# A change to a kernel

A Trainium2 kernel in raw Bass. Each change is traced through the code before it is run; then its result is given, and at the end why.

## The inputs

From the reference program:

~~~python
kernel_name = 'mk_adaln_d2_jaxref_r8_19e8a1'
~~~

The reference program's inputs, by name, type and shape:

~~~text
L0_attn_x: float32 [1, 2048, 128]
L0_attn_ln_w: float32 [4, 128]
L0_attn_ln_b: float32 [4, 128]
L0_attn_log_dt: float32 [4, 128]
L0_attn_A_re_log: float32 [4, 128, 32]
L0_attn_A_im: float32 [4, 128, 32]
L0_attn_C_re: float32 [4, 128, 32]
L0_attn_C_im: float32 [4, 128, 32]
L0_attn_D_skip: float32 [4, 128]
L0_attn_W_out: float32 [4, 256, 128]
L0_attn_b_out: float32 [4, 256]
L0_ffn_P_w: float32 [64, 128]
L0_ffn_U1: float32 [12, 64]
L0_ffn_U2: float32 [12, 64]
L0_ffn_U3: float32 [12, 64]
L0_ffn_W1: float32 [12, 512, 128]
L0_ffn_W2: float32 [12, 128, 512]
L0_ffn_b2: float32 [12, 128]
L0_c: float32 [1, 128]
L0_wmod: float32 [128, 768]
L1_attn_Wq: float32 [128, 128]
L1_attn_Wf: float32 [128, 128]
L1_attn_Wi: float32 [128, 128]
L1_attn_Wo: float32 [128, 128]
L1_ffn_wqkv: float32 [2, 128, 1536]
L1_ffn_q_scale: float32 [2, 64]
L1_ffn_k_scale: float32 [2, 64]
L1_ffn_wo: float32 [2, 512, 128]
L1_ffn_ln_g: float32 [2, 128]
L1_ffn_ln_b: float32 [2, 128]
L1_ffn_w1: float32 [2, 128, 682]
L1_ffn_b1: float32 [2, 682]
L1_ffn_w2: float32 [2, 341, 128]
L1_ffn_b2: float32 [2, 128]
L1_c: float32 [1, 128]
L1_wmod: float32 [128, 768]
~~~

## The kernel

This version passes the check below. Parts that the changes do not touch are left out, as marked.

~~~python
import math
from contextlib import ExitStack
import numpy as np
import concourse.bass as bass
from concourse import mybir
STAGE = "full"
F32 = mybir.dt.float32
F32R = mybir.dt.float32r
ALU = mybir.AluOpType
ACT = mybir.ActivationFunctionType
AX = mybir.AxisListType
P = 128
N_TOK = 2048
TILES = N_TOK // P
BLOCKS = N_TOK // 512
EPS_LN = 1e-5
S4_LAYERS = 4
MODES = 32
GROUPS = P // MODES
HG = P // GROUPS
CHUNK = 64
# ... lines 22 to 31 left out
PIECES = 4
# ... lines 33 to 38 left out
DEPTH, HEADS, HEAD_DIM, WINDOW = 2, 8, 64, 64
# ... lines 40 to 44 left out
def rotary_tables():
    half = np.arange(0, HEAD_DIM, 2, dtype=np.float32)
# ... lines 47 to 51 left out
    scale = base[None, :] ** power[:, None]
# ... lines 53 to 84 left out
def program(nc, dram, out, stage):
    ctx = ExitStack()
    with ctx:
        sems = {}
        def sem(name):
            if name not in sems:
                sems[name] = ctx.enter_context(nc.semaphore(name))
            return sems[name]
        KEPT, MAIN, ARENA = 4608, 32768, 53000
        kept = ctx.enter_context(nc.sbuf_tensor("kept", [P, KEPT], F32))
        with nc.sbuf_tensor("main", [P, MAIN], F32) as main:
# ... lines 96 to 106 left out
        bank = [ctx.enter_context(nc.psum_tensor(f"bank{i}", [P, 512], F32)) for i in range(8)]
# ... lines 108 to 120 left out
        def keep(*dims, parts=P):
            n = int(np.prod(dims))
            for start, end, tensor in stretches:
                if top[0] < end < top[0] + n:
                    top[0] = end
            at = top[0]
            top[0] += n
            return carve(at, *dims, parts=parts)
# ... lines 129 to 131 left out
        hT = keep(N_TOK)
        ident = keep(P)
# ... lines 134 to 136 left out
        mod = keep(12)
        one_plus = keep(12)
# ... lines 139 to 141 left out
        neg_half = keep(TILES)
        stats = keep(TILES, 6)
        mean_var = keep(TILES, 2)
# ... lines 145 to 151 stand in the diff
        tp = keep(P, CHUNK)
        wmod_sb = tp.rearrange("p a b -> p (a b)")[:, 0:2 * 768].rearrange("p (a b) -> p a b", a=2)
        back = keep(HG, 2, P, parts=CHUNK)
        pow_re = keep(HG, CHUNK)
        pow_im = keep(HG, CHUNK)
        k_re = keep(HG, CHUNK)
        k_im = keep(HG, CHUNK)
        b_re, b_im = (k_re.rearrange("p a b -> p (a b)")[:, i * HG * CHUNKS:(i + 1) * HG * CHUNKS].rearrange("p (h c) -> p h c", c=CHUNKS) for i in (0, 1))
        s_a, s_b = (k_im.rearrange("p a b -> p (a b)")[:, i * HG * CHUNKS:(i + 1) * HG * CHUNKS].rearrange("p (h c) -> p h c", c=CHUNKS) for i in (0, 1))
        z_tok = keep(TILES, P)
# ... lines 162 to 209 left out
        moe_norm = keep(TILES, P)
# ... lines 211 to 221 left out
        gla_norm = keep(TILES, P)
# ... lines 223 to 254 left out
        ff_norm = carve(at_heads, TILES, P)
# ... lines 256 to 275 left out
        LN_A, LN_B, LN_C, LN_D = 0, 1 + S4_LAYERS, 2 + S4_LAYERS, 3 + S4_LAYERS
        LN_S4, LN_FF = 1, 4 + S4_LAYERS
        def going_back(n):
            return n if isinstance(n, int) and n == LN_A else n - S4_LAYERS
        def ln_pe_tokens(pe, src, written=None, base=0):
            for b in range(BLOCKS):
                if written is not None:
                    pe.wait_ge(sem(written), base + b + 1)
                for t in range(4):
                    c = 4 * b + t
                    last = nc.tensor.transpose(bank[b][:, t * P:(t + 1) * P], src[:, c * P:(c + 1) * P], ident)
# ... lines 287 to 324 stand in the diff
                                     bias=bias, scale=scale).then_inc(sem(out_name), 1)
        CLOSE, FAR = slice(0, NEAR), slice(NEAR, N_EXP)
# ... lines 327 to 341 left out
        def s4_dve_powers(dve, chain, G):
# ... lines 343 to 382 left out
            V.tensor_tensor(c2_im, s5, s6, ALU.add).then_inc(sem("s4_coef"), 1)
            dve.wait_ge(sem("s4_coef"), G + 1)
            V.tensor_tensor(four(pow_re), hi(anc_re), lo(anc_re), ALU.mult)
            link(V.tensor_tensor(four(k_re), hi(anc_im), lo(anc_im), ALU.mult))
            V.tensor_tensor(pow_re, pow_re, k_re, ALU.subtract).then_inc(sem("s4_pow_re"), 1)
            dve.wait_ge(sem("s4_pow_re"), G + 1)
            V.tensor_tensor(k_re, pow_re, c2_re.unsqueeze(2).to_broadcast([P, HG, CHUNK]), ALU.mult).then_inc(sem("s4_k_re"), 1)
        def s4_dve_layer(dve, chain, L, more):
            V = nc.vector
            link = chain.link
            if more:
# ... lines 394 to 407 stand in the diff
                    last = V.scalar_tensor_tensor(zu[0:CHUNK, :, 2 * c + half], z_tok[r, c, :], rstd[r, c:c + 1],
                                                  ln_wb[r, 1, :], ALU.mult, ALU.add)
# ... lines 410 to 412 left out
            for k in range(PIECES):
                dve.wait_ge(sem("s4_in_ps"), L * PIECES + k + 1)
# ... lines 415 to 441 left out
            dve.wait_ge(sem("s4_y"), L * PIECES + PIECES)
            V.transpose(yT, glu_sig).then_inc(sem("s4_yT"), 1)
            for b in range(BLOCKS):
                dve.wait_ge(sem("s4_sig"), L * BLOCKS + b + 1)
                sl = slice(512 * b, 512 * b + 512)
                link(V.scalar_tensor_tensor(glu_sig[:, sl], bank[4 + 2 * (b % 2)][:, :], b_out[:, 0:1],
                                            glu_sig[:, sl], ALU.add, ALU.mult))
# ... lines 449 to 477 stand in the diff
                        last = T.matmul(bank[k][32 * g:32 * g + 32, 2 * MODES * (hh % PIECE):2 * MODES * (hh % PIECE + 1)],
                                        zu[0:CHUNK, HG * g + hh, :], back[:, hh, :, 32 * g:32 * g + 32], start=True, stop=True)
                last.then_inc(sem("s4_in_ps"), 1)
# ... lines 481 to 487 stand in the diff
                        last = T.matmul(bank[4 + k][32 * g:32 * g + 32, CHUNK * (hh % PIECE):CHUNK * (hh % PIECE + 1)],
                                        zu[:, HG * g + hh, :], tp[:, HG * g + hh, :], start=True, stop=True)
                last.then_inc(sem("s4_y_ps"), 1)
            pe.wait_ge(sem("s4_y_ps"), (L + 1) * PIECES)
            pe.sem_inc(sem("s4_tp_free"), 1)
            pe.wait_ge(sem("s4_yT"), L + 1)
            for b in range(BLOCKS):
                if b >= 2:
                    pe.wait_ge(sem("s4_h"), L * BLOCKS + b - 1)
# ... lines 497 to 500 left out
        def s4_act_magnitudes(act, G):
            A = nc.scalar
            act.wait_ge(sem("s4_prm_in"), G * 16 + 16)
            A.activation(exps, prm[:, 0:2, :], ACT.Exp).then_inc(sem("s4_exps"), 1)
# ... lines 505 to 507 left out
            A.activation(mag, mag, ACT.Exp).then_inc(sem("s4_mag"), 1)
        def s4_act_decay(act, G):
            nc.scalar.activation(r_chunk, dta[:, 0, :], ACT.Exp, scale=float(CHUNK)).then_inc(sem("s4_mag"), 1)
        def s4_act_sines(act, G, which, done):
            A = nc.scalar
            act.wait_ge(sem("s4_theta"), G + 1)
            A.activation(sn[:, :, which], theta[:, :, which], ACT.Sin)
            A.activation(turns[:, :, which], theta[:, :, which], ACT.Sin, scale=0.5).then_inc(sem(done), 1)
            act.wait_ge(sem(done), G * 3 + 1)
            A.activation(theta[:, :, which], turns[:, :, which], ACT.Square).then_inc(sem(done), 1)
            act.wait_ge(sem(done), G * 3 + 2)
            A.activation(cosn[:, :, which], theta[:, :, which], ACT.Copy, scale=-2.0, bias=1.0).then_inc(sem(done), 1)
        def s4_act_layer(act, L, more):
# ... lines 521 to 535 stand in the diff
            if more:
                s4_act_sines(act, L + 1, CLOSE, "s4_sin")
# ... lines 538 to 540 left out
            for k in range(PIECES):
                act.wait_ge(sem("s4_y_ps"), L * PIECES + k + 1)
                A.activation(y_act.rearrange("p i h -> p h i")[:, PIECE * k:PIECE * (k + 1), :],
                             bank[4 + k][:, :].rearrange("p (h i) -> p h i", i=CHUNK)[:, :, ::-1],
                             ACT.Gelu_apprx_tanh).then_inc(sem("s4_y"), 1)
            act.wait_ge(sem("s4_yT"), L + 1)
            for b in range(BLOCKS):
                act.wait_ge(sem("s4_glu_ps"), L * BLOCKS + b + 1)
                A.activation(glu_sig[:, 512 * b:512 * b + 512], bank[5 + 2 * (b % 2)][:, :],
                             ACT.Sigmoid, bias=b_out[:, 1:2]).then_inc(sem("s4_sig"), 1)
        def s4_pool_powers(pool, chain, G):
            G_ = nc.gpsimd
# ... lines 553 to 555 left out
            G_.tensor_tensor(pow_im, pow_im, k_im, ALU.add).then_inc(sem("s4_pow_im"), 1)
            pool.wait_ge(sem("s4_coef"), G + 1)
            pool.wait_ge(sem("s4_pow_im"), G + 1)
            G_.tensor_tensor(k_im, pow_im, small[9].unsqueeze(2).to_broadcast([P, HG, CHUNK]), ALU.mult).then_inc(sem("s4_k_im"), 1)
# ... lines 560 to 565 left out
            G_.tensor_tensor(g_re, phi_c, c2r, ALU.mult)
            G_.tensor_tensor(g_im, phi_c, c2i, ALU.mult)
            G_.tensor_tensor(g_x, phi_s, c2i, ALU.mult)
            chain.link(G_.tensor_tensor(g_y, phi_s, c2r, ALU.mult))
            G_.tensor_tensor(g_re, g_re, g_x, ALU.subtract)
            G_.tensor_tensor(g_im, g_im, g_y, ALU.add).then_inc(sem("s4_phases"), 1)
        def s4_pool_angles(pool, chain, G):
            G_ = nc.gpsimd
# ... lines 574 to 580 stand in the diff
            link(G_.tensor_scalar(turns, theta, 1.0 / (2 * math.pi), MAGIC, ALU.mult, ALU.add))
            G_.tensor_scalar(turns, turns, MAGIC, None, ALU.subtract).then_inc(sem("s4_turns"), 1)
# ... lines 583 to 586 left out
        def s4_sp_layer(sp, L, first, more):
            whole = (lambda x: x) if isinstance(L, int) else sp.snap
# ... lines 589 to 595 stand in the diff
                sp.dma_start(prm, dram["prm"][L + 1]).then_inc(sem("s4_prm_in"), 16)
            if not first:
                sp.wait_ge(sem("s4_h"), h)
                turn()
            for dst, name in ((skip, "skip"), (ln_wb, "ln_wb"), (w_out, "w_out"), (b_out, "b_out")):
                sp.dma_start(dst, dram[name][L]).then_inc(sem("s4_layer_in"), 16)
            for name in ("s4_tp_free", "s4_pow_re", "s4_pow_im"):
                sp.wait_ge(sem(name), one)
                turn()
# ... lines 605 to 608 left out
            sp.wait_ge(sem("s4_k_rows"), rows)
            turn()
            sp.dma_start(k_pad[:, 0:CHUNK].rearrange("(g h) m -> g h m", g=GROUPS), k_rows).then_inc(sem("s4_k_out"), 16)
            sp.wait_ge(sem("s4_k_out"), k_out)
            turn()
            for g in range(GROUPS):
                src = bass.AP(tensor=k_pad.tensor, offset=g * HG * 2 * CHUNK, ap=[[1, CHUNK], [2 * CHUNK, HG], [1, CHUNK]])
                sp.dma_start(tp[0:CHUNK, HG * g:HG * (g + 1), :], src).then_inc(sem("s4_toep_in"), 16)
            sp.wait_ge(sem("s4_u"), one)
            turn()
            for ri, src in ((0, u_re), (1, u_im)):
                for g in range(GROUPS):
                    at = CHUNK + MODES * ri
# ... lines 622 to 628 stand in the diff
            act.wait_ge(sem("moe_shifted"), 1)
            A.activation(weight, logit, ACT.Exp).then_inc(sem("moe_exp"), 1)
            act.wait_ge(sem("moe_w2_in"), 16)
            for e in range(EXPERTS):
                A.activation(w2_high_s[:, e], w2_low[:, e], ACT.Copy).then_inc(sem("moe_w2_high"), 1)
            def high(b, e):
                act.wait_ge(sem("moe_raw"), b * EXPERTS + e + 1)
                A.activation(x_high_s[:, e % AHEAD, :], x_low[:, e % AHEAD, :], ACT.Copy).then_inc(sem("moe_x_high"), 1)
            def block_of_tokens(b, more):
                for e in range(AHEAD, EXPERTS):
                    high(b, e)
                for m in range(HID_CHUNKS):
                    act.wait_ge(sem("moe_h"), b * HID_CHUNKS + m + 1)
                    A.activation(hid_low[:, m, :], bank[m][:, :], ACT.Gelu)
                    A.activation(hid_high_s[:, m, :], bank[m][:, :], ACT.Gelu).then_inc(sem("moe_hid_high"), 1)
# ... lines 644 to 651 left out
        def moe_dve(dve, link):
# ... lines 653 to 663 left out
            half = TILES // 2
# ... lines 665 to 677 left out
            link(V.tensor_scalar(room, room, -1.0, float(TOP), ALU.mult, ALU.add))
            link(V.tensor_tensor(g3(ranks), g3(ranks), room.unsqueeze(2).to_broadcast(wide), ALU.is_le))
            link(V.tensor_tensor(equal, equal, ranks, ALU.mult))
            link(V.tensor_tensor(above, above, equal, ALU.add))
            dve.wait_ge(sem("moe_exp"), 1)
            link(V.tensor_tensor(weight, weight, above, ALU.mult))
            link(V.tensor_reduce(total, g3(weight), AX.X, ALU.add))
            link(V.reciprocal(total, total))
            V.tensor_tensor(g3(weight), g3(weight), total.unsqueeze(2).to_broadcast(wide), ALU.mult).then_inc(sem("moe_weight"), 1)
# ... lines 687 to 693 stand in the diff
                dve.sem_inc(sem(name), n)
            def raw(b, e):
# ... lines 696 to 700 left out
                cols = slice(512 * b, 512 * b + 512) if isinstance(b, int) else bass.ts(b, 512)
                V.tensor_tensor(x_low[:, e % AHEAD, :], hT[:, cols], share1[:, e, :], ALU.mult).then_inc(sem("moe_raw"), 1)
# ... lines 703 to 706 left out
            def block_of_tokens(b, more):
# ... lines 708 to 712 left out
                dve.sem_inc(sem("moe_share_free1"), 1)
# ... lines 714 to 732 left out
                dve.sem_inc(sem("moe_share_free2"), 1)
# ... lines 734 to 737 left out
                V.scalar_tensor_tensor(xT[:, cols], y_acc, gate[:, 5:6], xT[:, cols],
                                       ALU.mult, ALU.add).then_inc(sem("moe_x"), 1)
# ... lines 740 to 749 left out
        def moe_pe(pe):
            T = nc.tensor
            pe.wait_ge(sem("x_s4"), BLOCKS)
            ln_pe_tokens(pe, xT)
# ... lines 754 to 760 stand in the diff
                pe.wait_ge(sem("moe_addr"), c // 4 + 1)
                last = T.matmul(bank[4 + c // half][:, 36 * (c % half):36 * (c % half) + 36],
                                addr[:, c * P:(c + 1) * P], u_sb, start=True, stop=True)
                if c % half == half - 1:
                    last.then_inc(sem("moe_logit_ps"), 1)
            pe.wait_ge(sem("moe_weight"), 1)
            for c in range(TILES):
                last = T.transpose(bank[c // 4][0:36, (c % 4) * P:(c % 4 + 1) * P], weight[:, c, :], ident)
# ... lines 769 to 776 left out
            with pe.Fori(0, BLOCKS) as b:
                for e in range(EXPERTS):
# ... lines 779 to 785 left out
                    if e == EXPERTS - 1:
                        pe.wait_ge(sem("moe_h"), b * HID_CHUNKS + HID_CHUNKS)
                        pe.sem_inc(sem("moe_x_used"), 1)
# ... lines 789 to 803 left out
                for e in range(2, EXPERTS):
                    pe.wait_ge(sem("moe_y_read"), b * EXPERTS + e + 1)
                    for m in range(HID_CHUNKS):
                        last = output(e, m)
# ... lines 808 to 814 stand in the diff
                    c, j = 2 * k + i // 2, i % 2
                    last = A.activation(soft[:, c, j, :], bank[k][:, i * P:(i + 1) * P], ACT.Exp,
                                        bias=neg_max[:, c, j:j + 1], accum_out=soft_sum[:, c, j:j + 1])
                last.then_inc(sem("gla_exp"), 1)
            for b in range(BLOCKS):
                act.wait_ge(sem("gla_T_ps"), 2 * b + 2)
                sl = slice(512 * b, 512 * b + 512)
                A.activation(keepT[:, sl], bank[2 * b % 8 + 1][:, :], ACT.Copy)
                A.activation(kT[:, sl], bank[2 * b % 8 + 1][:, :], ACT.Copy, scale=-1.0, bias=1.0).then_inc(sem("gla_k"), 1)
        def gla_dve(dve, link):
# ... lines 825 to 843 left out
            for v in range(LIN_DIM):
# ... lines 845 to 852 left out
                V.tensor_tensor_scan(state[i], keepT, kv[i], 0.0, ALU.mult, ALU.add).then_inc(sem("gla_state"), 1)
            for b in range(BLOCKS):
                dve.wait_ge(sem("gla_o_ps"), b + 1)
                sl = slice(512 * b, 512 * b + 512)
                V.scalar_tensor_tensor(xT[:, sl], bank[4 + b][:, :], gate[:, 8:9], xT[:, sl], ALU.mult, ALU.add).then_inc(sem("gla_x"), 1)
        def gla_pe(pe):
            T = nc.tensor
            pe.wait_ge(sem("moe_x"), BLOCKS + 1)
# ... lines 861 to 867 stand in the diff
                    last.then_inc(sem("gla_logit_ps"), 1)
            pe.wait_ge(sem("gla_exp"), 8)
            for b in range(BLOCKS):
                pe.wait_ge(sem("gla_soft"), 2 * b + 2)
                for j in range(2):
                    for t in range(4):
                        last = T.transpose(bank[2 * b + j][:, t * P:(t + 1) * P], soft[:, 4 * b + t, j, :], ident)
                    last.then_inc(sem("gla_T_ps"), 1)
            def values(v):
                for b in range(BLOCKS):
                    if v:
                        pe.wait_ge(sem("gla_kv"), BLOCKS * (v - 1) + b + 1)
                    T.matmul(bank[b][:, :], wi_sb[:, v, :], hT[:, 512 * b:512 * b + 512], start=True, stop=True).then_inc(sem("gla_v_ps"), 1)
# ... lines 881 to 893 left out
                    last.then_inc(sem("gla_read_used"), 1)
        PROJECTED = ((0, 1, 2), (3, 6, 7))
# ... lines 896 to 902 stand in the diff
                        q, k, v = PROJECTED[c % 2]
                        act.wait_ge(sem("ff_qk_ps"), L * TILES + c + 1)
                        if c >= 2:
                            act.wait_ge(sem("ff_norm2"), L * TILES + c - 1)
                        A.activation(squares[:, 2 * (c % 2)], bank[q][:, :], ACT.Square).then_inc(sem("ff_sq"), 1)
                        A.activation(squares[:, 2 * (c % 2) + 1], bank[k][:, :], ACT.Square).then_inc(sem("ff_sq"), 1)
                    if c:
                        act.wait_ge(sem("ff_norm2"), L * TILES + c)
                        A.activation(norms[:, c - 1], norms[:, c - 1], ACT.Sqrt).then_inc(sem("ff_norm"), 1)
                    if c < TILES:
# ... lines 913 to 915 left out
                        A.activation(v_tok[:, c, :], bank[v][:, :], ACT.Copy).then_inc(sem("ff_v"), 1)
                    if c:
                        for name, dst, bk in (("q", qhT, 4), ("k", khT, 5)):
                            act.wait_ge(sem(f"ff_{name}T_ps"), L * TILES + c)
                            A.activation(dst[:, :, (c - 1) * P:c * P], bank[bk][:, :].rearrange("p (j t) -> p j t", j=4),
                                         ACT.Copy).then_inc(sem(f"ff_{name}T"), 1)
                def exponentials(c):
                    act.wait_ge(sem("at_bias"), L * TILES + c + 1)
                    first = WINDOW if c == 0 else 0
                    for h in range(HEADS):
                        i = HEADS * (c % 2) + h
                        A.activation(scores[:, i, first:KEYS], scores[:, i, first:KEYS], ACT.Exp,
                                     scale=row_scale[:, c % 2, h:h + 1], bias=row_bias[:, c % 2, h:h + 1],
                                     accum_out=row_sum[:, c % 2, h:h + 1]).then_inc(sem("at_exp"), 1)
                exponentials(0)
                for c in range(TILES):
# ... lines 932 to 934 left out
                    A.activation(probsT[:, 4:8, :], bank[4][:, :].rearrange("p (a b) -> p a b", a=4), ACT.Copy).then_inc(sem("at_PT_act"), 1)
                    act.wait_ge(sem("at_o_ps"), L * TILES + c + 1)
                    if c % 4 == 0 and c:
# ... lines 938 to 943 stand in the diff
                                 scale=cols[:, 7:8]).then_inc(sem("ff_nT"), 1)
                n = len(FF_CHUNKS)
                for b in range(BLOCKS):
                    for i, (at, size) in enumerate(FF_CHUNKS):
# ... lines 948 to 951 left out
                        A.activation(ff_g[0:size, i, :], bank[FF_BANKS[i][1]][0:size, :], ACT.Gelu,
                                     bias=cols[0:size, 3 + i:4 + i]).then_inc(sem("ff_gelu"), 1)
        def ff_dve(dve, chain):
            V = nc.vector
# ... lines 956 to 962 stand in the diff
            def shift(name):
                V.memset(sT[HEAD_DIM:P, 0:1], 0.0)
                V.tensor_copy(sT[0:HEAD_DIM, :], hT[0:HEAD_DIM, :])
                V.tensor_copy(sT[HEAD_DIM:P, 1:N_TOK], hT[HEAD_DIM:P, 0:N_TOK - 1]).then_inc(sem(name), 1)
            with dve.Fori(0, DEPTH) as L:
                chain.body(L, FF_DVE_LINKS)
                shift("ff_s")
                dve.wait_ge(sem("ff_tables"), L + 1)
                for c in range(TILES + 1):
                    i = c % 2
                    for j, dst in ((0, q_rot), (1, k_rot)):
# ... lines 974 to 985 left out
                        if j == 1 and c:
                            dve.wait_ge(sem("ff_norm"), L * TILES + c)
# ... lines 988 to 994 left out
                dve.sem_inc(sem("ff_wqkv_free"), 1)
                def masked(c, ks):
                    i = c % 2
                    first = WINDOW if c == 0 else 0
                    if c >= 2:
                        dve.wait_ge(sem("at_P"), L * TILES + c - 1)
                    for k in ks:
# ... lines 1002 to 1004 left out
                        V.tensor_tensor(scores[:, h0:h0 + 3:2, first:KEYS], s2[:, :, first:KEYS],
                                        mask_sb[:, first:KEYS].unsqueeze(1).to_broadcast([P, 2, KEYS - first]),
                                        ALU.add).then_inc(sem("at_s"), 1)
                def maxima(c):
                    i = c % 2
                    first = WINDOW if c == 0 else 0
# ... lines 1011 to 1019 left out
                def attended(b):
                    dve.wait_ge(sem("at_wo_ps"), L * BLOCKS + b + 1)
                    sl = slice(512 * b, 512 * b + 512)
                    V.tensor_tensor(hT[:, sl], hT[:, sl], bank[5][:, :], ALU.add).then_inc(sem("at_h"), 1)
# ... lines 1024 to 1050 left out
                dve.sem_inc(sem("ff_tables_free"), 1)
# ... lines 1052 to 1054 left out
                def fed(b):
                    dve.wait_ge(sem("ff_y_ps"), L * BLOCKS + b + 1)
                    sl = slice(512 * b, 512 * b + 512)
                    V.scalar_tensor_tensor(hT[:, sl], bank[4 + b % 2][:, :], cols[:, 6:7], hT[:, sl], ALU.add, ALU.add).then_inc(sem("ff_x"), 1)
                for b in range(BLOCKS):
                    for i, (at, size) in enumerate(FF_CHUNKS):
                        k = n * b + i
                        dve.wait_ge(sem("ff_gelu"), L * n * BLOCKS + k + 1)
                        V.scalar_tensor_tensor(ff_h[0:size, n * (b % 2) + i, :], bank[FF_BANKS[i][0]][0:size, :], cols[0:size, i:i + 1],
                                               ff_g[0:size, i, :], ALU.add, ALU.mult).then_inc(sem("ff_act"), 1)
# ... lines 1065 to 1068 left out
                dve.sem_inc(sem("ff_w_free"), 1)
            chain.leave(DEPTH)
            for b in range(BLOCKS):
                sl = slice(512 * b, 512 * b + 512)
                V.scalar_tensor_tensor(xT[:, sl], hT[:, sl], gate[:, 11:12], xT[:, sl], ALU.mult, ALU.add).then_inc(sem("x_ff"), 1)
        def ff_pe(pe):
            T = nc.tensor
# ... lines 1076 to 1082 stand in the diff
                def project(c):
                    q, k, v = PROJECTED[c % 2]
# ... lines 1085 to 1105 left out
                def score(c, ks):
                    first = WINDOW if c == 0 else 0
# ... lines 1108 to 1192 left out
        def _(sp):
            sp.dma_start(ident, dram["ident"]).then_inc(sem("consts_in"), 16)
# ... lines 1195 to 1200 left out
            sp.dma_start(k_pad[:, CHUNK:2 * CHUNK], k_im[:, 0, :]).then_inc(sem("s4_zero_out"), 16)
# ... lines 1202 to 1206 left out
            if stage != "s4d":
                sp.wait_ge(sem("x_s4"), BLOCKS)
                for dst, name in ((pw_sb, "pw"), (u_sb, "u"), (b2_sb, "b2")):
                    sp.dma_start(dst, dram[name]).then_inc(sem("moe_consts_in"), 16)
# ... lines 1211 to 1214 left out
                sp.wait_ge(sem("moe_wT_out"), 16)
                with sp.Fori(0, BLOCKS) as b:
# ... lines 1217 to 1223 stand in the diff
                sp.wait_ge(sem("moe_x"), BLOCKS + 1)
                for dst, name in ((wqf_sb, "wqf"), (wi_sb, "wi"), (wo8_sb, "wo8")):
                    sp.dma_start(dst, dram[name]).then_inc(sem("gla_w_in"), 16)
            if stage == "full":
                sp.wait_ge(sem("gla_x"), BLOCKS)
                sp.dma_start(mask_sb, dram["mask"]).then_inc(sem("ff_consts_in"), 16)
# ... lines 1230 to 1243 stand in the diff
            sp.dma_start(out.rearrange("o (c i) d -> i (o c) d", i=P), ff_norm).then_inc(sem("stored"), 16)
            sp.wait_ge(sem("stored"), 16)
# ... lines 1246 to 1276 stand in the diff
                    if v >= 2:
# ... lines 1278 to 1284 stand in the diff
                    for i in range(4):
                        row = qk_rows[:, i, :].unsqueeze(1).to_broadcast([P, TILES, HEAD_DIM])
                        last = nc.gpsimd.tensor_tensor(scaled[:, i], scaled[:, i], row, ALU.mult)
                    last.then_inc(sem("ff_tables"), 1)
                    for c in range(TILES + 1):
# ... lines 1290 to 1295 left out
                        if c < TILES:
                            i = c % 2
                            pool.wait_ge(sem("ff_rot"), L * 2 * TILES + 2 * c + 1)
                            nc.gpsimd.tensor_tensor(q_rot[:, i], q_rot[:, i], rot_tmp[:, 2 * i], ALU.add).then_inc(sem("ff_q"), 1)
                            pool.wait_ge(sem("ff_rot"), L * 2 * TILES + 2 * c + 2)
                            chain.mark(nc.gpsimd.tensor_tensor(k_rot[:, i], k_rot[:, i], rot_tmp[:, 2 * i + 1], ALU.add))
                    for c in range(TILES):
# ... lines 1303 to 1305 left out
                        two = slice(HEADS * (c % 2), HEADS * (c % 2 + 1))
                        inv = lambda n: row_inv[:, c % 2].unsqueeze(2).to_broadcast([P, HEADS, n])
                        if c:
                            nc.gpsimd.tensor_tensor(probs_before.rearrange("p (h j) -> p h j", j=WINDOW)[:, two],
# ... lines 1310 to 1316 stand in the diff
            act.wait_ge(sem("consts_in"), 48)
            nc.scalar.activation(cond_sig, cond, ACT.Sigmoid).then_inc(sem("cond_sig"), 1)
            act.wait_ge(sem("mod_ready"), 1)
            s4_act_magnitudes(act, 0)
# ... lines 1321 to 1327 stand in the diff
            if stage != "s4d":
                moe_act(act)
# ... lines 1330 to 1333 left out
            for b in range(BLOCKS):
                act.wait_ge(sem("result_ps"), b + 1)
                nc.scalar.activation(ff_norm[:, 4 * b:4 * b + 4, :], bank[b][:, :].rearrange("p (a b) -> p a b", a=4), ACT.Copy).then_inc(sem("result"), 1)
        @block.vector
        def _(dve):
# ... lines 1339 to 1351 left out
            V.scalar_tensor_tensor(gate, mod_sign, -1.0, mod_abs, ALU.add, ALU.mult).then_inc(sem("mod_ready"), 1)
# ... lines 1353 to 1363 left out
            dve.wait_ge(sem("s4_h"), S4_LAYERS * BLOCKS)
            for b in range(BLOCKS):
                sl = slice(512 * b, 512 * b + 512)
                V.scalar_tensor_tensor(xT[:, sl], hT[:, sl], gate[:, 2:3], xT[:, sl], ALU.mult, ALU.add).then_inc(sem("x_s4"), 1)
# ... lines 1368 to 1375 left out
        def _(pe):
# ... lines 1377 to 1383 left out
            pe.sem_inc(sem("s4_tp_free"), 1)
# ... lines 1385 to 1473 left out
~~~

## The check

Each version is built for the chip and then run in the instruction-level simulator with its race detector on. The run must end, and the outputs must be finite and agree with the reference within bounds. A version can fail by a data race, a semaphore race, a deadlock, NaN or inf, wrong values, a read of memory that it has not written, or a refusal by the build. The simulator fills memory that was never written with NaN and refuses most reads of bytes that still belong to an earlier tile. The race detector takes semaphore waits and drains, with what follows from them, as order. Queue order serves between TensorE's matmuls and transposes, except in the row-tile case below; on another engine it does not order a compute instruction's write after an earlier compute instruction's read, whatever the distance. It also counts as data races, when nothing orders them, two engines on one PSUM bank and 32-partition quadrant, reads included; two matmuls from different row tiles of one tiling mode into one bank and quadrant; and two Pool instructions in which different Q7 cores both read or both write the same 16 partitions, the cores being counted from each operand's start partition. A wait on an engine's compute instruction covers its earlier compute instructions. Most reads of SBUF or PSUM bytes last written under another tensor's name are refused, padding included.

## Change 1, to the kernel above

~~~diff
--- before.py
+++ after.py
@@ -145,7 +145,10 @@
         rstd = keep(TILES)
         var_eps = keep(TILES)
         eps_col = keep(TILES)
-        turn_mark = keep(3)
+        neg_mean = keep(TILES // 2)
+        neg_one = keep(TILES // 2)
+        shift = keep(TILES // 2)
+        turn_mark = keep(4)
         pool_mark = keep(1)
         top[0] = phase_base = KEPT
         zu = keep(P, CHUNKS)
@@ -287,38 +290,55 @@
                 last.then_inc(sem("ln_tokens"), 1)
         def ln_pe_back(pe, n, normed):
             for b in range(BLOCKS):
-                pe.wait_ge(sem("ln_normed"), going_back(n) * BLOCKS + b + 1)
+                pe.wait_ge(sem("ln_normed" if b < 2 else "ln_normed_act"), going_back(n) * 2 + b % 2 + 1)
                 for t in range(4):
                     c = 4 * b + t
                     last = nc.tensor.transpose(bank[4 + b][:, t * P:(t + 1) * P], normed[:, c, :], ident)
                 last.then_inc(sem("ln_back"), 1)
         def ln_dve_stats(dve, n):
-            for b in range(BLOCKS):
-                dve.wait_ge(sem("ln_tokens"), n * BLOCKS + b + 1)
-                for t in range(4):
-                    c = 4 * b + t
-                    nc.vector.bn_stats(stats[:, c, :], bank[b][:, t * P:(t + 1) * P]).then_inc(sem("ln_stats"), 1)
-            dve.wait_ge(sem("ln_stats"), n * TILES + TILES)
-            nc.vector.memset(turn_mark[:, 0:1], 0.0)
-            for c in range(TILES):
-                nc.vector.bn_aggr(mean_var[:, c, :], stats[:, c, :]).then_inc(sem("ln_aggr"), 1)
+            for half in range(2):
+                for b in (2 * half, 2 * half + 1):
+                    dve.wait_ge(sem("ln_tokens"), n * BLOCKS + b + 1)
+                    for t in range(4):
+                        c = 4 * b + t
+                        nc.vector.bn_stats(stats[:, c, :], bank[b][:, t * P:(t + 1) * P]).then_inc(sem("ln_stats"), 1)
+                dve.wait_ge(sem("ln_stats"), n * TILES + 8 * (half + 1))
+                nc.vector.memset(turn_mark[:, half:half + 1], 0.0)
+                for c in range(8 * half, 8 * half + 8):
+                    nc.vector.bn_aggr(mean_var[:, c, :], stats[:, c, :]).then_inc(sem("ln_aggr"), 1)
         def ln_dve(dve, n, normed):
             ln_dve_stats(dve, n)
-            dve.wait_ge(sem("ln_rstd"), n + 1)
-            for b in range(BLOCKS):
+            dve.wait_ge(sem("ln_rstd"), n * 2 + 1)
+            for b in range(2):
                 for t in range(4):
                     c = 4 * b + t
                     last = nc.vector.tensor_scalar(normed[:, c, :], bank[b][:, t * P:(t + 1) * P],
                                                    mean_var[:, c, 0:1], rstd[:, c:c + 1],
                                                    ALU.subtract, ALU.mult)
-                    if t == 3:
-                        last.then_inc(sem("ln_normed"), 1)
-        def ln_pool(pool, n):
-            pool.wait_ge(sem("ln_aggr"), n * TILES + TILES)
-            nc.gpsimd.tensor_tensor(var_eps, mean_var[:, :, 1], eps_col, ALU.add).then_inc(sem("ln_eps"), 1)
-            pool.wait_ge(sem("ln_eps"), n + 1)
-            nc.gpsimd.tensor_tensor(rstd, var_eps, neg_half, ALU.pow).then_inc(sem("ln_rstd"), 1)
-        def ln_act(act, n, out_name, dst, scale, bias):
+                last.then_inc(sem("ln_normed"), 1)
+        def ln_pool(pool, n, shared):
+            G_ = nc.gpsimd
+            for half in range(2):
+                tiles = slice(8 * half, 8 * half + 8)
+                pool.wait_ge(sem("ln_aggr"), n * TILES + 8 * (half + 1))
+                G_.tensor_tensor(var_eps[:, tiles], mean_var[:, tiles, 1], eps_col[:, tiles], ALU.add).then_inc(sem("ln_eps"), 1)
+                if half and shared:
+                    G_.tensor_tensor(neg_mean, mean_var[:, tiles, 0], neg_one, ALU.mult)
+                pool.wait_ge(sem("ln_eps"), n * 2 + half + 1)
+                G_.tensor_tensor(rstd[:, tiles], var_eps[:, tiles], neg_half[:, tiles], ALU.pow).then_inc(sem("ln_rstd"), 1)
+            if shared:
+                pool.wait_ge(sem("ln_rstd"), n * 2 + 2)
+                G_.tensor_tensor(shift, neg_mean, rstd[:, tiles], ALU.mult).then_inc(sem("ln_shift"), 1)
+        def ln_act_normalise(act, n, normed):
+            act.wait_ge(sem("ln_shift"), going_back(n) + 1)
+            for b in (2, 3):
+                for t in range(4):
+                    c = 4 * b + t
+                    last = nc.scalar.activation(normed[:, c, :], bank[b][:, t * P:(t + 1) * P], ACT.Identity,
+                                                bias=shift[:, c - 8:c - 7], scale=rstd[:, c:c + 1])
+                last.then_inc(sem("ln_normed_act"), 1)
+        def ln_act(act, n, normed, out_name, dst, scale, bias):
+            ln_act_normalise(act, n, normed)
             for b in range(BLOCKS):
                 act.wait_ge(sem("ln_back"), going_back(n) * BLOCKS + b + 1)
                 nc.scalar.activation(dst[:, 512 * b:512 * b + 512], bank[4 + b][:, :], ACT.Identity,
@@ -394,14 +414,14 @@
                 s4_dve_angles(dve, L + 1)
             ln_dve_stats(dve, LN_S4 + L)
             dve.wait_ge(sem("s4_layer_in"), L * 64 + 64)
-            V.memset(turn_mark[:, 1:2], 0.0)
+            V.memset(turn_mark[:, 2:3], 0.0)
             dve.wait_ge(sem("ln_aggr"), (LN_S4 + L + 1) * TILES)
             for c in range(TILES):
                 last = V.scalar_tensor_tensor(z_tok[:, c, :], bank[c // 4][:, (c % 4) * P:(c % 4 + 1) * P], mean_var[:, c, 0:1],
                                               ln_wb[:, 0, :], ALU.subtract, ALU.mult)
             link(last)
-            dve.wait_ge(sem("ln_rstd"), LN_S4 + L + 1)
-            V.memset(turn_mark[:, 2:3], 0.0)
+            dve.wait_ge(sem("ln_rstd"), (LN_S4 + L) * 2 + 2)
+            V.memset(turn_mark[:, 3:4], 0.0)
             for c in range(TILES):
                 for half in range(2):
                     r = slice(CHUNK * half, CHUNK * half + CHUNK)
@@ -449,29 +469,32 @@
                 V.tensor_tensor(hT[:, sl], hT[:, sl], glu_sig[:, sl], ALU.add).then_inc(sem("s4_h"), 1)
         def s4_pe_layer(pe, L, first):
             T = nc.tensor
-            ln_pe_tokens(pe, hT, "lnA_out" if first else "s4_h", 0 if first else (L - 1) * BLOCKS)
-            pe.wait_ge(sem("s4_pow_re"), L + 1)
-            pe.wait_ge(sem("s4_pow_im"), L + 1)
-            pe.sem_inc(sem("pe_turn"), 1)
-            for q in range(HG // 2):
-                if q >= 4:
-                    pe.wait_ge(sem("s4_back"), L * (HG // 2) + q - 3)
-                    pe.sem_inc(sem("pe_turn"), 1)
-                for i in range(4):
-                    last = T.transpose(bank[4 + q % 4][0:CHUNK, i * P:(i + 1) * P], (pow_re, pow_im)[i % 2][:, 2 * q + i // 2, :], ident)
-                last.then_inc(sem("s4_back_ps"), 1)
+            ln_pe_tokens(pe, hT, "ln_out" if first else "s4_h", 0 if first else (L - 1) * BLOCKS)
             pe.wait_ge(sem("s4_k_re"), L + 1)
             pe.wait_ge(sem("s4_k_im"), L + 1)
             for k in range(PIECES):
-                pe.wait_ge(sem("s4_back"), L * (HG // 2) + HG // 2 - 3 + k)
                 T.matmul(bank[4 + k][0:GROUPS, :], sel[:, 0, :], k_re[:, PIECE * k:PIECE * (k + 1), :], start=True, stop=False)
                 T.matmul(bank[4 + k][0:GROUPS, :], sel[:, 1, :], k_im[:, PIECE * k:PIECE * (k + 1), :], start=False, stop=True).then_inc(sem("s4_k_ps"), 1)
             pe.wait_ge(sem("s4_k_rows"), L * (PIECES + 1) + 1)
             pe.wait_ge(sem("s4_layer_in"), L * 64 + 64)
             T.matmul(bank[4][0:GROUPS, 0:HG], sel[:, 0, :], small[8], start=True, stop=False)
             T.matmul(bank[4][0:GROUPS, 0:HG], ident[0:GROUPS, 0:GROUPS], skip, start=False, stop=True).then_inc(sem("s4_k_ps"), 1)
+            pe.wait_ge(sem("s4_pow_re"), L + 1)
+            pe.wait_ge(sem("s4_pow_im"), L + 1)
+            pe.sem_inc(sem("turn"), 1)
+            for q in range(HG // 2):
+                if q >= 4:
+                    pe.wait_ge(sem("s4_back"), L * (HG // 2) + q - 3)
+                else:
+                    pe.wait_ge(sem("s4_k_rows"), L * (PIECES + 1) + (q + 1 if q else PIECES + 1))
+                pe.sem_inc(sem("turn"), 1)
+                for i in range(4):
+                    last = T.transpose(bank[4 + q % 4][0:CHUNK, i * P:(i + 1) * P], (pow_re, pow_im)[i % 2][:, 2 * q + i // 2, :], ident)
+                last.then_inc(sem("s4_back_ps"), 1)
+            pe.wait_ge(sem("s4_back"), (L + 1) * (HG // 2))
+            pe.sem_inc(sem("turn"), 1)
             pe.wait_ge(sem("s4_z"), L + 1)
-            pe.sem_inc(sem("pe_turn"), 1)
+            pe.sem_inc(sem("turn"), 1)
             for k in range(PIECES):
                 for hh in range(PIECE * k, PIECE * (k + 1)):
                     for g in range(GROUPS):
@@ -481,7 +504,6 @@
             pe.wait_ge(sem("s4_toep_in"), L * 16 * PIECES + 16 * PIECES)
             pe.wait_ge(sem("s4_pow_moved"), L * 128 + 128)
             pe.wait_ge(sem("s4_u_moved"), L * 128 + 128)
-            pe.wait_ge(sem("s4_k_rows"), (L + 1) * (PIECES + 1))
             for k in range(PIECES):
                 for hh in range(PIECE * k, PIECE * (k + 1)):
                     for g in range(GROUPS):
@@ -521,15 +543,15 @@
             A = nc.scalar
             if more:
                 s4_act_magnitudes(act, L + 1)
-            for q in range(HG // 2):
-                act.wait_ge(sem("s4_back_ps"), L * (HG // 2) + q + 1)
-                A.activation(back[:, 2 * q:2 * q + 2], bank[4 + q % 4][0:CHUNK, :].rearrange("p (a b c) -> p a b c", a=2, b=2), ACT.Copy).then_inc(sem("s4_back"), 1)
             for k in range(PIECES):
                 act.wait_ge(sem("s4_k_ps"), L * (PIECES + 1) + k + 1)
                 src = bank[4 + k][0:GROUPS, :].rearrange("p (a b) -> p a b", a=PIECE)
                 A.activation(k_rows[:, PIECE * k:PIECE * (k + 1), 0:CHUNK - 1], src[:, :, 1:CHUNK], ACT.Copy).then_inc(sem("s4_k_rows"), 1)
             act.wait_ge(sem("s4_k_ps"), (L + 1) * (PIECES + 1))
             A.activation(k_rows[:, :, CHUNK - 1], bank[4][0:GROUPS, 0:HG], ACT.Copy).then_inc(sem("s4_k_rows"), 1)
+            for q in range(HG // 2):
+                act.wait_ge(sem("s4_back_ps"), L * (HG // 2) + q + 1)
+                A.activation(back[:, 2 * q:2 * q + 2], bank[4 + q % 4][0:CHUNK, :].rearrange("p (a b c) -> p a b c", a=2, b=2), ACT.Copy).then_inc(sem("s4_back"), 1)
             if more:
                 act.wait_ge(sem("s4_phases"), L + 1)
                 s4_act_decay(act, L + 1)
@@ -574,7 +596,7 @@
             wide = [P, HG, N_EXP]
             def link(instruction):
                 chain.link(instruction)
-                pool.sem_inc(sem("pool_turn"), 1)
+                pool.sem_inc(sem("turn"), 1)
             pool.wait_ge(sem("s4_dta"), G + 1)
             link(G_.tensor_tensor(theta, dta[:, 1, :].unsqueeze(2).to_broadcast(wide),
                                   expo.unsqueeze(1).to_broadcast(wide), ALU.mult))
@@ -589,7 +611,7 @@
             one, rows, k_out = whole(L + 1), whole((L + 1) * (PIECES + 1)), whole(L * 16 + 16)
             toep_in, h = whole(L * 16 * PIECES), L if first else whole(L * BLOCKS)
             def turn():
-                sp.sem_inc(sem("sp_turn"), 1)
+                sp.sem_inc(sem("turn"), 1)
             if more:
                 sp.wait_ge(sem("s4_coef"), one)
                 turn()
@@ -622,7 +644,7 @@
                     sp.dma_start(zu[at:at + MODES, HG * g:HG * (g + 1), :], src[32 * g:32 * g + 32]).then_inc(sem("s4_u_moved"), 16)
         def moe_act(act):
             A = nc.scalar
-            ln_act(act, LN_B, "lnB_out", hT, one_plus[:, 4:5], mod[:, 3:4])
+            ln_act(act, LN_B, moe_norm, "ln_out", hT, one_plus[:, 4:5], mod[:, 3:4])
             act.wait_ge(sem("moe_w1_in"), 16)
             for e in range(EXPERTS):
                 A.activation(w1_high_s[:, e, :], w1_low[:, e, :], ACT.Copy).then_inc(sem("moe_w1_high"), 1)
@@ -687,7 +709,7 @@
             for b in range(BLOCKS):
                 dve.wait_ge(sem("moe_wT_ps"), b + 1)
                 V.tensor_copy(weightT[:, 512 * b:512 * b + 512], bank[b][0:36, :]).then_inc(sem("moe_wT"), 1)
-            dve.wait_ge(sem("lnB_out"), BLOCKS)
+            dve.wait_ge(sem("ln_out"), 2 * BLOCKS)
         def moe_dve_blocks(dve, chain):
             V = nc.vector
             for name, n in (("moe_share_free1", 1), ("moe_share_free2", 1), ("moe_y_read", 2), ("moe_x", 1)):
@@ -754,7 +776,7 @@
             ln_pe_back(pe, LN_B, moe_norm)
             pe.wait_ge(sem("moe_consts_in"), 48)
             for b in range(BLOCKS):
-                pe.wait_ge(sem("lnB_out"), b + 1)
+                pe.wait_ge(sem("ln_out"), BLOCKS + b + 1)
                 T.matmul(bank[b][0:ADDR, :], pw_sb, hT[:, 512 * b:512 * b + 512], start=True, stop=True).then_inc(sem("moe_addr_ps"), 1)
             half = TILES // 2
             for c in range(TILES):
@@ -808,7 +830,7 @@
                     last.then_inc(sem("moe_y_ps"), 1)
         def gla_act(act):
             A = nc.scalar
-            ln_act(act, LN_C, "lnC_out", hT, one_plus[:, 7:8], mod[:, 6:7])
+            ln_act(act, LN_C, gla_norm, "ln_out", hT, one_plus[:, 7:8], mod[:, 6:7])
             for k in range(8):
                 act.wait_ge(sem("gla_max"), k + 1)
                 for i in range(4):
@@ -861,7 +883,7 @@
             ln_pe_tokens(pe, xT)
             ln_pe_back(pe, LN_C, gla_norm)
             pe.wait_ge(sem("gla_w_in"), 48)
-            pe.wait_ge(sem("lnC_out"), BLOCKS)
+            pe.wait_ge(sem("ln_out"), 3 * BLOCKS)
             for c in range(TILES):
                 last = T.matmul(bank[c // 2][:, 256 * (c % 2):256 * (c % 2) + 256], hT[:, c * P:(c + 1) * P], wqf_sb, start=True, stop=True)
                 if c % 2:
@@ -896,7 +918,7 @@
         FF_BANKS = ((0, 1), (2, 3), (6, 7))
         def ff_act(act):
             A = nc.scalar
-            ln_act(act, LN_D, "lnD_out", hT, one_plus[:, 10:11], mod[:, 9:10])
+            ln_act(act, LN_D, ff_norm, "ln_out", hT, one_plus[:, 10:11], mod[:, 9:10])
             with act.Fori(0, DEPTH) as L:
                 for c in range(TILES + 1):
                     if c < TILES:
@@ -938,6 +960,7 @@
                         act.wait_ge(sem("at_wo_ps"), L * BLOCKS + c // 4)
                     A.activation(oT[0:HEAD_DIM, :, (c % 4) * P:(c % 4 + 1) * P], bank[6][0:HEAD_DIM, :].rearrange("p (j t) -> p j t", j=4),
                                  ACT.Copy).then_inc(sem("at_o_even"), 1)
+                ln_act_normalise(act, LN_FF + L, ff_norm)
                 for b in range(BLOCKS):
                     act.wait_ge(sem("ln_back"), (LN_FF - S4_LAYERS) * BLOCKS + L * BLOCKS + b + 1)
                     A.activation(nT[:, 512 * b:512 * b + 512], bank[4 + b][:, :], ACT.Identity, bias=cols[:, 8:9],
@@ -956,7 +979,7 @@
             link = chain.link
             ln_dve(dve, LN_D, ff_norm)
             dve.wait_ge(sem("ff_consts_in"), 16)
-            dve.wait_ge(sem("lnD_out"), BLOCKS)
+            dve.wait_ge(sem("ln_out"), 4 * BLOCKS)
             dve.sem_inc(sem("ff_wqkv_free"), 1)
             dve.sem_inc(sem("ff_w_free"), 1)
             dve.sem_inc(sem("ff_tables_free"), 1)
@@ -1076,7 +1099,7 @@
             pe.wait_ge(sem("gla_x"), BLOCKS)
             ln_pe_tokens(pe, xT)
             ln_pe_back(pe, LN_D, ff_norm)
-            pe.wait_ge(sem("lnD_out"), BLOCKS)
+            pe.wait_ge(sem("ln_out"), 4 * BLOCKS)
             with pe.Fori(0, DEPTH) as L:
                 pe.wait_ge(sem("ff_s"), L + 1)
                 pe.wait_ge(sem("ff_wqkv_in"), L * 48 + 48)
@@ -1217,7 +1240,7 @@
                     free = sp.snap(b + 1)
                     for r, (dst, name) in enumerate(((share1, "1"), (share2, "2"))):
                         sp.wait_ge(sem("moe_share_free" + name), free)
-                        sp.sem_inc(sem("sp_turn"), 1)
+                        sp.sem_inc(sem("turn"), 1)
                         rows = share_d[(r + 1) * EXPERTS:(r + 2) * EXPERTS, bass.ts(b, 512)]
                         sp.dma_start(dst, rows.partition_broadcast(P)).then_inc(sem("moe_share_in" + name), 16)
             if stage not in ("s4d", "moe"):
@@ -1230,14 +1253,14 @@
                 with sp.Fori(0, DEPTH) as L:
                     one = sp.snap(L + 1)
                     sp.wait_ge(sem("ff_wqkv_free"), one)
-                    sp.sem_inc(sem("sp_turn"), 1)
+                    sp.sem_inc(sem("turn"), 1)
                     sp.dma_start(wqkv_sb, dram["wqkv"][L]).then_inc(sem("ff_wqkv_in"), 16)
                     sp.dma_start(qk_rows, dram["qk_rows"][L]).then_inc(sem("ff_wqkv_in"), 16)
                     sp.wait_ge(sem("ff_tables_free"), one)
-                    sp.sem_inc(sem("sp_turn"), 1)
+                    sp.sem_inc(sem("turn"), 1)
                     sp.dma_start(scaled, dram["tables"]).then_inc(sem("ff_wqkv_in"), 16)
                     sp.wait_ge(sem("ff_w_free"), one)
-                    sp.sem_inc(sem("sp_turn"), 1)
+                    sp.sem_inc(sem("turn"), 1)
                     for dst, name in ((wo_sb, "wo"), (wf1_sb, "wf1"), (wf2_sb, "wf2"), (cols, "cols")):
                         sp.dma_start(dst, dram[name][L]).then_inc(sem("ff_w_in"), 16)
             sp.wait_ge(sem("result"), BLOCKS)
@@ -1246,31 +1269,32 @@
         @block.gpsimd
         def _(pool):
             nc.gpsimd.memset(eps_col, EPS_LN)
+            nc.gpsimd.memset(neg_one, -1.0)
             nc.gpsimd.memset(ones, 1.0)
             nc.gpsimd.memset(neg_half, -0.5).then_inc(sem("p_set"), 1)
             pool.wait_ge(sem("p_set"), 1)
-            ln_pool(pool, LN_A)
+            ln_pool(pool, LN_A, shared=True)
             chain = Chain(pool, sem("p_chain"))
             pool.wait_ge(sem("s4_consts_in"), 32)
             s4_pool_angles(pool, chain, 0)
             s4_pool_powers(pool, chain, 0)
             with pool.Fori(0, S4_LAYERS - 1) as L:
                 chain.body(L, 4)
-                ln_pool(pool, LN_S4 + L)
+                ln_pool(pool, LN_S4 + L, shared=False)
                 s4_pool_angles(pool, chain, L + 1)
                 pool.wait_ge(sem("s4_pow_moved"), L * 128 + 128)
                 pool.wait_ge(sem("s4_u"), L + 1)
                 s4_pool_powers(pool, chain, L + 1)
             chain.leave(S4_LAYERS - 1)
-            ln_pool(pool, LN_S4 + S4_LAYERS - 1)
+            ln_pool(pool, LN_S4 + S4_LAYERS - 1, shared=False)
             if stage != "s4d":
-                ln_pool(pool, LN_B)
+                ln_pool(pool, LN_B, shared=True)
                 for w_high_s, w_low, w_low_s, n in ((w1_high_s, w1_low, w1_low_s, "1"), (w2_high_s, w2_low, w2_low_s, "2")):
                     for e in range(EXPERTS):
                         pool.wait_ge(sem(f"moe_w{n}_high"), e + 1)
                         nc.gpsimd.tensor_tensor(w_low_s[:, e], w_low[:, e], w_high_s[:, e], ALU.subtract).then_inc(sem(f"moe_w{n}_low"), 1)
             if stage not in ("s4d", "moe"):
-                ln_pool(pool, LN_C)
+                ln_pool(pool, LN_C, shared=True)
                 for v in range(LIN_DIM):
                     i = v % 2
                     pool.wait_ge(sem("gla_state"), v + 1)
@@ -1278,7 +1302,7 @@
                         pool.wait_ge(sem("gla_read_used"), v - 1)
                     nc.gpsimd.tensor_tensor(read[i], state[i], qT, ALU.mult).then_inc(sem("gla_read"), 1)
             if stage == "full":
-                ln_pool(pool, LN_D)
+                ln_pool(pool, LN_D, shared=True)
                 with pool.Fori(0, DEPTH) as L:
                     chain.body(L, TILES)
                     pool.wait_ge(sem("ff_wqkv_in"), L * 48 + 48)
@@ -1310,7 +1334,7 @@
                                                     scores[:, two, 0:WINDOW], inv(WINDOW), ALU.mult)
                         nc.gpsimd.tensor_tensor(probs_own[:, two], scores[:, two, WINDOW:KEYS], inv(P),
                                                 ALU.mult).then_inc(sem("at_P"), 1)
-                    ln_pool(pool, LN_FF + L)
+                    ln_pool(pool, LN_FF + L, shared=True)
                 chain.leave(DEPTH)
         @block.scalar
         def _(act):
@@ -1321,7 +1345,7 @@
             s4_act_decay(act, 0)
             s4_act_sines(act, 0, CLOSE, "s4_sin")
             s4_act_sines(act, 0, FAR, "s4_sin_far")
-            ln_act(act, LN_A, "lnA_out", hT, one_plus[:, 1:2], mod[:, 0:1])
+            ln_act(act, LN_A, z_tok, "ln_out", hT, one_plus[:, 1:2], mod[:, 0:1])
             with act.Fori(0, S4_LAYERS - 1) as L:
                 s4_act_layer(act, L, more=True)
             s4_act_layer(act, S4_LAYERS - 1, more=False)
~~~

### Trace

1. Hunks in order.
 - 145: `turn_mark` goes from 3 to 4 columns; new `neg_mean`, `neg_one`, `shift`, 8 floats each.
 - 287: LN stats, aggregation and Pool work split into halves of 8 tiles. DVE normalises banks 0-1, ACT banks 2-3. New semaphores `ln_normed_act`, `ln_shift`; `ln_rstd` and `ln_eps` now count 2 per LN.
 - 394: S4 DVE uses `turn_mark` columns 2 and 3, and waits `(LN_S4 + L) * 2 + 2`.
 - 449-481: PE does the k matmuls before the `back` transposes (banks 4-7); one `s4_k_rows` wait is removed.
 - 521: ACT takes the same order.
 - 449, 574, 589, 1217, 1230: `pe_turn`, `pool_turn` and `sp_turn` become `turn`.
 - 622-1076 and 1321: `lnA_out`..`lnD_out` become `ln_out`; `ln_act` gets `normed`; 938 adds `ln_act_normalise` in the ff loop.
 - 1246-1310: `neg_one` memset; `shared` flags.

2. Space. The growth is 24 + 1 = 25 floats in `kept` (4608). The printed allocations are hT 2048, ident 128, mod and one_plus 24, neg_half 16, stats 96, mean_var 32, rstd, var_eps and eps_col 48, and before the change turn_mark 3 and pool_mark 1. Lines 134-136 and 139-141 are left out, so the total cannot be formed. `top[0] = phase_base = KEPT` would silently overlap an overrun. With 100 bytes of growth nothing printed shows one; this stays residual doubt.

3. Names. Does `shift` clash with `def shift(name)`? That function is local to `ff_dve`, and `ln_act_normalise` and `ln_pool` take the outer tile. Is `neg_one` written before its read? Its memset precedes the `neg_half` memset that increments `p_set`, and `pool.wait_ge(sem("p_set"), 1)` covers earlier Pool instructions. The outer `tiles` after the loop is slice(8,16), as `shift` needs.

4. Counts. going_back gives A=0, B=5-4=1, C=2, D=3, FF=4+L.
 - `ln_normed`: DVE adds 2 per A, B, C, D, FF. PE at B waits 1*2+0+1=3 and 4; at FF, L=1, 5*2+1=11 and 12. Six such LNs give 12 in all.
 - `ln_normed_act`: b=2 and 3 give `b % 2` of 0 and 1, the same values, from ACT.
 - `ln_shift`: only shared LNs add, which are the same six; ACT waits 1..6.
 - `ln_rstd` counts every n. LN_A waits 1; S4 with L=0 waits (1+0)*2+2=4; LN_B with n=5 waits 11 on DVE. Pool waits `ln_eps` n*2+1 and n*2+2. LN_A leaves 2 and four S4 layers bring it to 10, so 11 is B's first half.
 - `ln_aggr` n*16+8 and n*16+16 fit the eight bn_aggr per half.
 Each of these has one incrementing engine.

5. `ln_out`: ACT alone increments it, 4 per A, B, C, D. S4's first PE layer waits 1..4, moe PE waits 5..8, moe DVE 8, gla 12, ff 16. FF's loop uses `ff_nT` instead. No wait can be met by another LN's increments.

6. Does `turn`, now incremented by PE, Pool and SP, race? No printed line waits on it, so no wait can be met by the wrong increment.

7. Pool chain at LN_A. Half 0: add, `ln_eps` 1, pow, `ln_rstd` 1. Half 1: add, then the neg_mean multiply, wait `ln_eps` 2, pow, `ln_rstd` 2. The shift multiply waits `ln_rstd` 2. Is neg_mean finished by then? It was issued before that pow on Pool, and a wait on an engine's compute instruction covers its earlier compute instructions. All operands are SBUF and full 128 partitions, so each Q7 core keeps its own 16; the Trainium skill's GPSIMD page warns only about reading partitions another core wrote.

8. Write after read. The next LN writes neg_mean and shift. The shift read of neg_mean increments `ln_shift`; ACT's reads of shift lead to `ln_normed_act`, PE `ln_back`, ACT `ln_out` (or `ff_nT`), then later PE tokens, DVE `ln_aggr` and Pool. Closed. For stats, DVE may pass on after `ln_rstd` n*2+1 alone, but its next bn_stats needs new `ln_tokens`, which comes after PE consumed both normalised halves, hence after half 1's `ln_aggr`.

9. Banks. DVE reads banks 0-1 while ACT reads banks 2-3: different banks, so no `PSUM_COLLISION` by the Trainium skill's PSUM page. DVE's bn_stats of banks 2-3 precede the aggregates behind `ln_shift`. PE writes bank 2 or 3 again only after `ln_pe_back` waited `ln_normed_act`. Half 0's pool work overlaps DVE's bn_aggr of tiles 8-15, on disjoint columns.

10. ACT's operands: bias `shift[:, c-8:c-7]` and scale `rstd[:, c:c+1]` are [P,1] pointers, which the ScalarE page allows. The value is rstd*x - mean*rstd, equal to (x-mean)*rstd. c=8 uses shift column 0; c=15 uses column 7.

11. New writer of tiles 8-15 of `normed`. Are older users of those bytes done? For moe_norm, `ln_shift` follows PE's `x_s4` wait; for gla_norm the `moe_x` wait; for ff_norm in the loop, every token wait leads back through `at_h`, `at_wo_ps`, `at_o_even`. DVE's write of tiles 0-7 still follows all four `ln_tokens` waits. z_tok at S4 is rewritten by DVE after PE tokens, behind `ln_out`.

12. S4 reorder, banks 4-7. The k matmuls lost their `s4_back` waits. First layer: those banks were read by ln_act, and PE waited `ln_out` 1..4. Later layers: the last readers are GELU, sigmoid and the DVE gate, all before `s4_h`, which the four token waits cover. The second group in bank 4 waits `s4_k_rows` 5L+1.

13. Transposes into banks 4..7. q=0 waits 5L+5, after ACT's fifth read, which covers all the earlier ones; q=1..3 wait 5L+2..4. q=4 waits `s4_back` 16L+1, q=15 waits 16L+12. ACT runs the k copies, the skip copy, then 16 back copies: PE's order, so no cycle. The skip needs `s4_layer_in` 64L+64, which SP issues after `s4_h` of the previous layer; SP's `s4_k_rows` wait comes later.

14. Removed waits. The old k matmuls made PE wait for all 16 `s4_back`; now `(L + 1) * (HG // 2)` does before the zu matmuls. The removed `(L+1)*5` wait on `s4_k_rows` is met at q=0. k_re is reused as b_re only after in-matmuls, still behind the k matmuls on PE. pow_re is rewritten after `s4_u`, which follows the transposes.

15. LN_A deadlock? ACT's sines need `s4_theta`, made after ln_pool(LN_A), which needs only DVE and PE tokens. PE's back for b=2 then waits for ACT. The printed lines show no edge from that PE stall back to theta.

16. Forecast: no fault found on the printed lines. The riskiest new access is ACT's read of banks 2-3 with `shift`, closed by `act.wait_ge(sem("ln_shift"), going_back(n) + 1)` and PE's wait on `ln_normed_act`. Residual doubt is the left-out `kept` sizes. The version is expected to pass.

Verdict before the run: it passes the check (chance of passing: 84 in 100).

### Result

The version passed the check.

## Why change 1 passed

A near version failed with a data race:

~~~text
RaceCondition: Single-core race (core 0)
READ(main) without proper synchronization with prior op WRITE(main) which is Activation instruction #46, but this READ is only synchronized with Activation instructions through #45.
Prior Instruction I-1052 : ACT Activation wait:S[s4_back_ps]>=R[Activation_tmp_1049] out=[dt.float32@main_set+18432:[[32768, 64], [1, 512]]] in=[dt.float32@bank4_set:[[512, 64], [1, 512]], 0, 1, 0] func=ActivationFunctionType.Copy  update:S[s4_back]++1
[cut]
~~~

From that version to this one:

~~~diff
--- before.py
+++ after.py
@@ -492,4 +492,6 @@
                     last = T.transpose(bank[4 + q % 4][0:CHUNK, i * P:(i + 1) * P], (pow_re, pow_im)[i % 2][:, 2 * q + i // 2, :], ident)
                 last.then_inc(sem("s4_back_ps"), 1)
+            pe.wait_ge(sem("s4_back"), (L + 1) * (HG // 2))
+            pe.sem_inc(sem("turn"), 1)
             pe.wait_ge(sem("s4_z"), L + 1)
             pe.sem_inc(sem("turn"), 1)
@@ -503,5 +505,4 @@
             pe.wait_ge(sem("s4_pow_moved"), L * 128 + 128)
             pe.wait_ge(sem("s4_u_moved"), L * 128 + 128)
-            pe.wait_ge(sem("s4_back"), (L + 1) * (HG // 2))
             for k in range(PIECES):
                 for hh in range(PIECE * k, PIECE * (k + 1)):
~~~

The easiest place to break was the S4 reorder on PE. `back` is now filled by ACT after the `k_rows` copies, and PE's first matmuls that read `zu` and `back` follow close behind. Before the change the `k` matmuls waited on `s4_back` up to `L * (HG // 2) + HG // 2 - 3 + k`, which reached 16L + 16 at the last piece, ahead of those matmuls. The change drops that wait. In the transpose loop the highest one left is `q - 3` = 12 at q = 15. The added `pe.wait_ge(sem("s4_back"), (L + 1) * (HG // 2))`, before the matmuls with `back[:, hh, :, 32 * g:32 * g + 32]`, restores the full count.

The near version had the same wait only after those matmuls, before the `tp` matmuls. Its message names an ACT Copy from `bank4` into `main`, `update:S[s4_back]++1`, on 64 partitions and 512 columns: the `back` copy. The reader's line is cut; it is likely the PE matmul on `back`, ordered only through Activation #45 and not #46. The rule comes from the check and the message: a read must be ordered after another engine's write by a wait that covers that write. The wait also keeps PE from writing banks 4-7 while ACT still reads them.

On a chip. No chip run of this version is shown, and a pass in the simulator leaves that open.

The trace in hindsight. The forecast was right. Step 14 decided it, with the `s4_back` wait before the matmuls on `back`. Step 9's order holds. Step 14's "k_re is reused as b_re only after in-matmuls" rested on left-out DVE lines. Step 8's claim about `ff_nT` and step 11's chain through `at_h`, `at_wo_ps`, `at_o_even` also lean on left-out lines. Step 2's doubt about the `kept` sizes is settled by the pass for this check; step 15's deadlock doubt too.

To carry over. When a reorder moves a producer's copies later and drops waits on its semaphore, recount the highest value the consumer has waited for before its first read, not merely somewhere in the block.
